# A change to a kernel

A Trainium2 kernel in raw Bass. Each change is traced through the code before it is run; then its result is given, and at the end why.

## The inputs

From the reference program:

~~~python
kernel_name = 'mk_adj_resnorm_d2_adj_256_8a5bd3'
~~~

The reference program's inputs, by name, type and shape:

~~~text
x: float32 [8, 2048, 256]
adj: int32 [2048, 2048]
L0_gnn_Wq: float32 [256, 256]
L0_gnn_bq: float32 [256]
L0_gnn_Wk: float32 [256, 256]
L0_gnn_bk: float32 [256]
L0_gnn_Wv: float32 [256, 256]
L0_gnn_bv: float32 [256]
L0_gnn_Wo: float32 [256, 256]
L0_gnn_bo: float32 [256]
L0_gnn_gamma: float32 [256]
L0_gnn_beta: float32 [256]
L1_gnn_W: float32 [256, 256]
L1_gnn_a: float32 [512, 1]
~~~

## The kernel

This version passes the check below. Parts that the changes do not touch are left out, as marked.

~~~python
from contextlib import ExitStack
import concourse.bass as bass
from concourse import mybir
ALU = mybir.AluOpType
ACT = mybir.ActivationFunctionType
F32 = mybir.dt.float32
F32R = mybir.dt.float32r
BF16 = mybir.dt.bfloat16
I32 = mybir.dt.int32
I8 = mybir.dt.int8
P = 128
HEADS = 4
CLIP = 10.0
EPS = 1e-5
ALPHA = 0.2
BIG = 1.0e38
CW = 512
RING = 8
LAG = 4
SEG = 256
def layer0(nc, x, xT, adjT, wqT, wkT, wvT, woT, bq, bk, bv, bo, gamma, beta, x1):
    B, N, F = x.shape
    KB = F // P
    DH = F // HEADS
    PAIRS = HEADS // 2
    JB = N // P
    NC = N // CW
    T = CW // P
    ROUNDS = NC * PAIRS
# ... lines 30 to 63 stand in the diff
        def sem(name):
            return ctx.enter_context(nc.semaphore(name))
        clip_hi = sb("clip_hi", [P, JB, N], I8)
        x_cols = sb("x_cols", [P, KB, N])
        k_split = sb("k_split", [P, HEADS, N], F32R)
        v_rows = sb("v_rows", [P, JB, F])
        q_hi = sb("q_hi", [P, 2, HEADS, CW], F32R)
        q_lo = sb("q_lo", [P, 2, HEADS, CW], F32R)
        probs = sb("probs", [P, RING, 2, CW])
        psums = sb("psums", [P, 2, 2, CW])
        inv_den = sb("inv_den", [P, 2, CW])
        seg_ctx = sb("seg_ctx", [P, 2, CW])
        ctx_t = sb("ctx_t", [P, 2, PAIRS, CW])
        x_rows = sb("x_rows", [P, 2, T, F])
        res = sb("res", [P, 2, T, F])
        wq = sb("wq", [P, KB, F])
        wk = sb("wk", [P, KB, F])
        wv = sb("wv", [P, KB, F])
        wo = sb("wo", [P, KB, F])
        bq_c = sb("bq_c", [P, PAIRS])
        bk_c = sb("bk_c", [P, PAIRS])
        bv_r = sb("bv_r", [P, F])
        bo_r = sb("bo_r", [P, F])
        gamma_r = sb("gamma_r", [P, F])
        beta_r = sb("beta_r", [P, F])
        ones = sb("ones", [P, HALF])
        bn = sb("bn", [P, 2, T, 6])
# ... lines 91 to 96 left out
        sc_ps = ctx.enter_context(nc.psum_tensor("sc_ps", [P, 2, 2, CW], F32))
        ctx_ps = ctx.enter_context(nc.psum_tensor("ctx_ps", [P, 2, CW], F32))
        den_ps = ctx.enter_context(nc.psum_tensor("den_ps", [P, CW], F32))
        prj_ps = ctx.enter_context(nc.psum_tensor("prj_ps", [P, CW], F32))
        s_w = sem("weights_loaded")
        s_adj = [sem(f"adj_loaded{i}") for i in range(4)]
        s_flag = sem("adj_flagged")
        s_ones = sem("ones_set")
        s_xT = sem("x_cols_loaded")
        s_x = [sem("x_rows_loaded0"), sem("x_rows_loaded1")]
        s_xfree = sem("x_rows_used")
        s_fill = sem("slot_filled")
        s_read = sem("slot_read")
        s_khi = sem("k_hi_ready")
        s_klo = sem("k_lo_ready")
        s_v = sem("v_ready")
        s_prj = sem("prj_filled")
        s_prjfree = sem("prj_read")
        s_qhi = sem("q_hi_ready")
        s_qlo = sem("q_lo_ready")
        s_exp = sem("probs_ready")
        s_pv = sem("context_added")
        s_pool = sem("segment_summed")
        s_den = sem("den_ready")
        s_ln = sem("den_logged")
        s_inv = sem("den_inverted")
        s_norm = sem("segment_normed")
        s_acc = sem("segment_added")
        s_xb = sem("x_plus_bo")
        s_xbeta = sem("x_plus_beta")
        s_bn = [sem("stats_1"), sem("stats_2")]
        s_ag = [sem("mean_var_1"), sem("mean_var_2")]
        s_ve = [sem("var_eps_1"), sem("var_eps_2")]
        s_pw = [sem("rstd_1"), sem("rstd_2")]
        s_rs = [sem("nmr_1"), sem("nmr_2")]
        s_n = [sem("normed_1"), sem("normed_2")]
        s_gam = sem("times_gamma")
        s_z = sem("plus_x")
        s_x1 = [sem("x1_stored0"), sem("x1_stored1")]
        def head_rows(hh):
            return slice(HALF * hh, HALF * hh + HALF)
        stage = probs[:, :, :, :].rearrange("p (s a) h i -> p s (a h i)", s=4).bitcast(I32)
        adj_v = adjT.rearrange("(q a p) (c i) -> c q p a i", p=P, a=4, i=CW)
        block = ctx.enter_context(nc.Block())
        @block.sync
        def _(sp):
            for w, d in ((wk, wkT), (wv, wvT), (wq, wqT), (wo, woT)):
                sp.dma_start(w[:, :, :], d.rearrange("(k p) o -> p k o", p=P)).then_inc(s_w, 16)
            sp.dma_start(x_cols[:, :, :], xT[0].rearrange("(k p) n -> p k n", p=P)).then_inc(s_xT, 16)
            for i in range(NC * 4):
                if i >= 4:
                    sp.wait_ge(s_flag, 2 * (i - 3))
# ... lines 149 to 179 stand in the diff
            pool.memset(minus_half[:, :], -0.5).then_inc(s_ones, 1)
            pool.wait_ge(s_ones, 2)
# ... lines 182 to 219 stand in the diff
                act.dma_start(t[:, :], d.partition_broadcast(P)).then_inc(s_w, 16)
            with nc.allow_non_contiguous_dma(reason="256 biases, once"):
                act.dma_start(bq_c[:, :], bq.rearrange("(k p) -> p k", p=P)).then_inc(s_w, 16)
# ... lines 223 to 275 stand in the diff
                    norm(b, NC - 2, t, 1)
# ... lines 277 to 282 stand in the diff
            pe.sem_inc(s_den, 2)
# ... lines 284 to 381 stand in the diff
            dve.sem_inc(s_prjfree, 1)
            dve.sem_inc(s_norm, 2)
# ... lines 384 to 546 stand in the diff
                offset(b, c - 1, 1)
                add_beta(b, c, 0)
                add_beta(b, c, 1)
# ... lines 550 to 557 stand in the diff
                    times_gamma(b, c, half)
# ... lines 559 to 567 stand in the diff
    JB = N // P
    NC = N // CW
    T = CW // P
    STEPS = NC * JB
    ERING = 8
    AHEAD = 3
    OUT_BANKS = 6
    TU, SU, WU = KB * NC, NC, JB
    USES = TU + SU + WU
    use_at = {u + 2 if u < TU + SU else 14 + (u - TU - SU) * 27 // JB: u for u in range(USES)}
    TAKEN = 4
    assert len(use_at) == USES and max(use_at) + TAKEN < STEPS - AHEAD
    assert NC * T == JB and B % 2 == 0 and B >= 4
    LATE = 3
    def max_at(j):
        return 21 + j * 27 // JB
    ROWS_AT = (53, 55, 57, 59)
    def count(b, per, n=0):
        i, s = b
        return i * (2 * per) + (s * per + n)
    def of_batch(d, b):
        i, s = b
        return d.rearrange("(i s) n f -> i s n f", s=2)[i + s // 2, s % 2]
    def following(b):
        return b[0], b[1] + 1
    def chunk_before(b, c):
        return (b, c - 1) if c else ((b[0], b[1] - 1), NC - 1)
    def run(engine, steps, prologue, tail):
        prologue()
        steps((0, 0), [0], False, True)
        with engine.Fori(0, B // 2 - 1) as i:
# ... lines 599 to 606 left out
    with ExitStack() as ctx:
        def sb(name, shape, dt=F32):
            return ctx.enter_context(nc.sbuf_tensor(name, shape, dt))
        def sem(name):
            return ctx.enter_context(nc.semaphore(name))
        mask = sb("mask", [P, JB, N], BF16)
        x_in = sb("x_in", [P, JB, F])
        x_cols = sb("x1_cols", [P, KB, N])
# ... lines 615 to 631 left out
        bn = sb("bn1", [P, T, 6])
# ... lines 633 to 640 left out
        stage = e[:, :, :].rearrange("p (s a) i -> p s (a i)", s=2).bitcast(I32)
        prep_ps = ctx.enter_context(nc.psum_tensor("prep_ps", [P, 2, CW], F32))
        out_ps = ctx.enter_context(nc.psum_tensor("out_ps", [P, OUT_BANKS, CW], F32))
        s_w = sem("b_weights_loaded")
        s_adj = [sem(f"b_adj_loaded{i}") for i in range(2)]
# ... lines 646 to 649 left out
        s_x = sem("x1_loaded")
# ... lines 651 to 670 left out
        s_bn = sem("b_stats")
        s_ag = sem("b_mean_var")
        s_ve = sem("b_var_eps")
        s_pw = sem("b_rstd")
        s_rs = sem("b_nmr")
# ... lines 676 to 717 left out
            def tail(b):
                store_chunk(b, NC - 1)
                for s in s_st:
                    sp.wait_ge(s, 16 + 16 * B * NC // 2)
# ... lines 722 to 745 left out
            def inverse_deviation(b, c):
                pool.wait_ge(s_ve, count(b, NC, c + 1))
                pool.tensor_tensor(rstd[:, :], var_eps[:, :], minus_half[:, :], ALU.pow).then_inc(s_pw, 1)
            def prologue():
                for j in range(JB):
                    if j % 4 == 0:
                        pool.wait_ge(s_mask, NC * (j // 4 + 1))
                    diag = mask[:, j, j * P:(j + 1) * P]
                    pool.affine_select(out=diag, in_=diag, compare_op=ALU.not_equal, fill=0.0,
                                       base=0, pattern=[[-1, P]], channel_multiplier=1).then_inc(s_diag, 1)
                reduce((0, 0))
# ... lines 757 to 763 left out
            def tail(b):
                residual(b, NC - 1)
                inverse_deviation(b, NC - 1)
# ... lines 767 to 814 left out
            def prologue():
                for u in range(USES):
                    take((0, 0), u)
                for n in range(AHEAD):
                    low_side((0, 0), n)
# ... lines 820 to 839 left out
            def tail(b):
                scale_h(b, NC - 1)
                exp_h(b, NC - 1)
                for t in range(T):
                    norm_h(b, NC - 1, t)
# ... lines 845 to 873 left out
            def prologue():
                for u in range(USES):
                    prepare((0, 0), u)
# ... lines 877 to 952 left out
            def invert(b, c):
                dve.wait_ge(s_mm, count(b, STEPS, ERING + (c + 1) * JB))
                for t in BANK_ORDER:
                    dve.reciprocal(rden[:, c % 2, t:t + 1], out_ps[:, bank(c, t), F:F + 1]).then_inc(s_rd, 1)
# ... lines 957 to 960 left out
            def stats(b, c, t):
                dve.wait_ge(s_r, count(b, NC, c + 1))
                dve.bn_stats(bn[:, t, :], h[:, c % 2, t, :]).then_inc(s_bn, 1)
            def variance(b, c):
                dve.wait_ge(s_bn, count(b, NC * T, T * (c + 1)))
                dve.memset(tick[:, :], 0.0)
                for t in range(T):
                    dve.bn_aggr(mv[:, t, :], bn[:, t, :]).then_inc(s_ag, 1)
                dve.wait_ge(s_ag, count(b, NC * T, T * (c + 1)))
                dve.tensor_scalar(var_eps[:, :], mv[:, :, 1], EPS, None, ALU.add).then_inc(s_ve, 1)
            def offset(b, c):
                dve.wait_ge(s_pw, count(b, NC, c + 1))
                dve.scalar_tensor_tensor(out=nmr[:, :], in0=mv[:, :, 0], scalar=-1.0, in1=rstd[:, :],
                                         op0=ALU.mult, op1=ALU.mult).then_inc(s_rs, 1)
# ... lines 975 to 1030 left out
            def tail(b):
                c = NC - 1
                invert(b, c)
                elu(b, c)
                for t in range(T):
                    stats(b, c, t)
                variance(b, c)
                offset(b, c)
            run(dve, steps, prologue, tail)
def build(nc, x, xT, adjT, wqT, wkT, wvT, woT, bq, bk, bv, bo, gamma, beta, W, a, out):
    x1 = nc.dram_tensor("x1", tuple(x.shape), F32, kind="Internal").ap()
# ... lines 1042 to 1065 left out
~~~

## The check

Each version is built for the chip and then run in the instruction-level simulator with its race detector on. The run must end, and the outputs must be finite and agree with the reference within bounds. A version can fail by a data race, a semaphore race, a deadlock, NaN or inf, wrong values, a read of memory that it has not written, or a refusal by the build. The simulator fills memory that was never written with NaN and refuses most reads of bytes that still belong to an earlier tile. The race detector takes semaphore waits and drains, with what follows from them, as order. Queue order serves between TensorE's matmuls and transposes, except in the row-tile case below; on another engine it does not order a compute instruction's write after an earlier compute instruction's read, whatever the distance. It also counts as data races, when nothing orders them, two engines on one PSUM bank and 32-partition quadrant, reads included; two matmuls from different row tiles of one tiling mode into one bank and quadrant; and two Pool instructions in which different Q7 cores both read or both write the same 16 partitions, the cores being counted from each operand's start partition. A wait on an engine's compute instruction covers its earlier compute instructions. Most reads of SBUF or PSUM bytes last written under another tensor's name are refused, padding included.

## Change 1, to the kernel above

~~~diff
--- before.py
+++ after.py
@@ -30,34 +30,48 @@
     STEPS = ROUNDS * JB
     HALF = P // 2
     LIM = CLIP * DH ** 0.5
-    KU = NC
-    VU = JB // T
-    USES = KU + VU + STEPS
     SJ = SEG // P
     SEGS = STEPS // SJ
     RSEGS = JB // SJ
     D_AT, I_AT, M_AT, A_AT = 5, 5, 7, 3
-    assert SJ == 2
-    PRJ = PAIRS * NC + T * NC
-    q_use, wo_use, count = {}, {}, 0
-    for p in range(PAIRS):
-        q_use[0, p] = count
-        count += 1
-    for c in range(NC):
+    VU = JB // 2
+    V_AHEAD = VU - 3
+    assert SJ == 2 and NC == 4 and JB == 16 and B >= 2
+    uses = {(0, 0): ("v", 5), (0, 1): ("k", 0, 1), (0, 3): ("v", 6), (0, 4): ("k", 1, 1), (0, 6): ("v", 7),
+            (0, 7): ("k", 2, 1), (0, 9): ("k", 3, 1), (1, 0): ("q", 1, 0), (1, 6): ("q", 1, 1)}
+    for c in range(1, NC):
         if c + 1 < NC:
-            q_use[c + 1, 0] = count
-            count += 1
-        if c >= 1:
-            for t in range(T):
-                wo_use[c - 1, t] = count
-                count += 1
-        if c + 1 < NC:
-            q_use[c + 1, 1] = count
-            count += 1
-    for t in range(T):
-        wo_use[NC - 1, t] = count
-        count += 1
-    assert count == PRJ
+            uses.update({(PAIRS * c + p, 0): ("q", c + 1, p) for p in range(PAIRS)})
+    uses.update({(PAIRS * c, 11 + t): ("o", t) for c in range(NC) for t in range(T)})
+    NEXT = {(6, 0): ("q", 0, 0), (6, 6): ("q", 0, 1), (7, 0): ("k", 0, 0), (7, 2): ("k", 1, 0),
+            (7, 4): ("k", 2, 0), (7, 6): ("k", 3, 0), (7, 8): ("v", 0), (7, 10): ("v", 1), (7, 12): ("v", 2),
+            (7, 14): ("v", 3), (7, 15): ("v", 4)}
+    order = sorted([*uses, *NEXT])
+    PRJ = len(order)
+    FIRST = len(NEXT)
+    LAST = B * PRJ
+    def count(b, per, n=0):
+        i, s = b
+        return i * per + (s * per + n)
+    def batch_of(d, b):
+        return d[b[0] + b[1]] if b[1] else d[b[0]]
+    def following(b):
+        return b[0], b[1] + 1
+    def back(b, n, per):
+        return (b, n) if n >= 0 else ((b[0], b[1] - 1), n + per)
+    def use_number(b, at, more):
+        skipped = 0 if more else sum(other < at for other in NEXT)
+        return count(b, PRJ, FIRST + order.index(at) - skipped)
+    def run(engine, prologue, chunk, tail):
+        prologue()
+        for c in range(2):
+            chunk((0, 0), c, c, True)
+        with engine.Fori(0, B - 1) as i:
+            for s, c in ((0, 2), (0, 3), (1, 0), (1, 1)):
+                chunk((i, s), c, 2, True)
+        for c in (2, 3):
+            chunk((B - 1, 0), c, 2, False)
+        tail((B - 1, 0))
     with ExitStack() as ctx:
         def sb(name, shape, dt=F32):
             return ctx.enter_context(nc.sbuf_tensor(name, shape, dt))
@@ -149,31 +163,27 @@
                 sp.dma_start(stage[:, i % 4, :].rearrange("p (a i) -> p a i", a=4),
                              adj_v[i // 4, i % 4]).then_inc(s_adj[i % 4], 16)
             def load_rows(b, c):
-                sp.wait_ge(s_xfree, b * NC + c + 1)
-                sp.dma_start(x_rows[:, c % 2, :, :], x[b, c * CW:(c + 1) * CW, :]
+                sp.wait_ge(s_xfree, count(b, NC, c + 1))
+                sp.dma_start(x_rows[:, c % 2, :, :], batch_of(x, b)[c * CW:(c + 1) * CW, :]
                              .rearrange("(t p) f -> p t f", p=P)).then_inc(s_x[c % 2], 16)
             def store_x1(b, c):
-                sp.wait_ge(s_n[1], (b * NC + c) * T + T)
-                sp.dma_start(x1[b, c * CW:(c + 1) * CW, :].rearrange("(t p) f -> p t f", p=P),
+                sp.wait_ge(s_n[1], count(b, NC * T, (c + 1) * T))
+                sp.dma_start(batch_of(x1, b)[c * CW:(c + 1) * CW, :].rearrange("(t p) f -> p t f", p=P),
                              res[:, c % 2, :, :]).then_inc(s_x1[c % 2], 16)
-            def batch(b, last):
-                load_rows(b, 0)
-                load_rows(b, 1)
-                load_rows(b, 2)
-                store_x1(b, 0)
-                load_rows(b, 3)
-                if not last:
-                    sp.wait_ge(s_prj, b * PRJ + q_use[NC - 1, 1] + 1)
-                    sp.dma_start(x_cols[:, :, :], xT[b + 1].rearrange("(k p) n -> p k n", p=P))\
-                      .then_inc(s_xT, 16)
-                store_x1(b, 1)
-                store_x1(b, 2)
-                store_x1(b, 3)
-            with sp.Fori(0, B - 1) as b:
-                batch(b, False)
-            batch(B - 1, True)
-            for s in s_x1:
-                sp.wait_ge(s, 16 + 16 * B * NC // 2)
+            def chunk(b, c, prev, more):
+                if prev == 2:
+                    store_x1(*back(b, c - 2, NC))
+                load_rows(b, c)
+                if c == 2 and more:
+                    sp.wait_ge(s_prj, use_number(b, (5, 0), more) + 1)
+                    sp.dma_start(x_cols[:, :, :], batch_of(xT, following(b))
+                                 .rearrange("(k p) n -> p k n", p=P)).then_inc(s_xT, 16)
+            def tail(b):
+                store_x1(b, NC - 2)
+                store_x1(b, NC - 1)
+                for s in s_x1:
+                    sp.wait_ge(s, 16 + 16 * B * NC // 2)
+            run(sp, lambda: None, chunk, tail)
         @block.gpsimd
         def _(pool):
             pool.memset(ones[:, :], 1.0).then_inc(s_ones, 1)
@@ -182,38 +192,40 @@
             pool.sem_inc(s_acc, 2)
             pool.sem_inc(s_pool, RING // SJ)
             def inverse_deviation(b, c, which):
-                pool.wait_ge(s_ve[which], b * NC + c + 1)
+                pool.wait_ge(s_ve[which], count(b, NC, c + 1))
                 pool.tensor_tensor(rstd[:, which, :], var_eps[:, which, :], minus_half[:, :], ALU.pow)\
                     .then_inc(s_pw[which], 1)
             def add_segment(b, q):
                 r, k = divmod(q, RSEGS)
                 c, p = divmod(r, PAIRS)
-                pool.wait_ge(s_norm, 2 + b * SEGS + q + 1)
-                pool.wait_ge(s_acc, 2 + b * SEGS + q)
+                pool.wait_ge(s_norm, count(b, SEGS, 2 + q + 1))
+                pool.wait_ge(s_acc, count(b, SEGS, 2 + q))
                 if k == 0:
                     pool.sem_inc(s_acc, 1)
                     return
                 pool.tensor_tensor(ctx_t[:, c % 2, p, :], ctx_t[:, c % 2, p, :], seg_ctx[:, q % 2, :],
                                    ALU.add).then_inc(s_acc, 1)
-            with pool.Fori(0, B) as b:
-                for q in range(SEGS):
-                    r, k = divmod(q, RSEGS)
-                    c, p = divmod(r, PAIRS)
-                    pool.wait_ge(s_den, b * SEGS + q + 1)
-                    pool.wait_ge(s_exp, b * STEPS + SJ * (q + 1))
-                    pool.tensor_tensor(psums[:, q % 2, :, :], probs[:, (SJ * q) % RING, :, :],
-                                       probs[:, (SJ * q + 1) % RING, :, :], ALU.add).then_inc(s_pool, 1)
-                    if q >= A_AT:
-                        add_segment(b, q - A_AT)
-                    if k == 1 and p == 1 and c >= 1:
-                        inverse_deviation(b, c - 1, 0)
-                    if k == 1 and p == 0 and c >= 2:
-                        inverse_deviation(b, c - 2, 1)
+            def chunk(b, c, prev, more):
+                for p in range(PAIRS):
+                    for k in range(RSEGS):
+                        q = (PAIRS * c + p) * RSEGS + k
+                        pool.wait_ge(s_den, count(b, SEGS, q + 1))
+                        pool.wait_ge(s_exp, count(b, STEPS, SJ * (q + 1)))
+                        pool.tensor_tensor(psums[:, q % 2, :, :], probs[:, (SJ * q) % RING, :, :],
+                                           probs[:, (SJ * q + 1) % RING, :, :], ALU.add).then_inc(s_pool, 1)
+                        if prev or q >= A_AT:
+                            add_segment(*back(b, q - A_AT, SEGS))
+                        if k == 1 and p == 1 and prev:
+                            inverse_deviation(*back(b, c - 1, NC), 0)
+                        if k == 1 and p == 0 and prev == 2:
+                            inverse_deviation(*back(b, c - 2, NC), 1)
+            def tail(b):
                 inverse_deviation(b, NC - 2, 1)
                 for q in range(SEGS - A_AT, SEGS):
                     add_segment(b, q)
                 inverse_deviation(b, NC - 1, 0)
                 inverse_deviation(b, NC - 1, 1)
+            run(pool, lambda: None, chunk, tail)
         @block.scalar
         def _(act):
             for t, d in ((bv_r, bv), (bo_r, bo), (gamma_r, gamma), (beta_r, beta)):
@@ -223,53 +235,66 @@
                 act.dma_start(bk_c[:, :], bk.rearrange("(k p) -> p k", p=P)).then_inc(s_w, 16)
             act.preload_act_table_set("natural_log_exp_and_others")
             act.wait_ge(s_w, 160)
-            def split_q_hi(b, c, p, k):
+            def k_hi(c, p):
+                for hh in range(2):
+                    r = head_rows(hh)
+                    act.activation(k_split[r, 2 * p + hh, c * CW:(c + 1) * CW], prj_ps[r, :], ACT.Identity,
+                                   bias=bk_c[r, p:p + 1]).then_inc(s_khi, 1)
+            def q_hi_part(c, p, k):
                 hh, d = ((0, 0), (0, 1), (1, 1), (1, 0))[k]
-                if k == 0:
-                    act.wait_ge(s_prj, b * PRJ + q_use[c, p] + 1)
                 r = head_rows(hh)
                 act.activation(q_hi[head_rows(d), c % 2, 2 * p + hh, :], prj_ps[r, :], ACT.Identity,
                                bias=bq_c[r, p:p + 1]).then_inc(s_qhi, 1)
             def norm(b, c, t, which):
                 if t == 0:
-                    act.wait_ge(s_rs[which], b * NC + c + 1)
+                    act.wait_ge(s_rs[which], count(b, NC, c + 1))
                     if which == 1:
-                        act.wait_ge(s_z, 2 * (b * NC + c) + 2)
+                        act.wait_ge(s_z, count(b, 2 * NC, 2 * c + 2))
                 act.activation(res[:, c % 2, t, :], res[:, c % 2, t, :], ACT.Identity,
                                scale=rstd[:, which, t:t + 1], bias=nmr[:, which, t:t + 1])\
                    .then_inc(s_n[which], 1)
             def invert(b, q):
-                act.wait_ge(s_den, 2 + b * SEGS + q + 1)
-                act.wait_ge(s_norm, b * SEGS + q + 1)
+                act.wait_ge(s_den, count(b, SEGS, 2 + q + 1))
+                act.wait_ge(s_norm, count(b, SEGS, q + 1))
                 act.activation(inv_den[:, q % 2, :], den_ps[:, :], ACT.Ln).then_inc(s_ln, 1)
-                act.wait_ge(s_ln, 1 + b * SEGS + q + 1)
+                act.wait_ge(s_ln, count(b, SEGS, 1 + q + 1))
                 act.activation(inv_den[:, q % 2, :], inv_den[:, q % 2, :], ACT.Exp, scale=-1.0)\
                    .then_inc(s_inv, 1)
-            with act.Fori(0, B) as b:
-                for c in range(NC):
-                    u = c
-                    act.wait_ge(s_fill, b * USES + u + 1)
-                    for h in range(HEADS):
-                        r = head_rows(h % 2)
-                        act.activation(k_split[r, h, c * CW:(c + 1) * CW], sc_ps[r, u % 2, h // 2, :],
-                                       ACT.Identity, bias=bk_c[r, h // 2:h // 2 + 1]).then_inc(s_khi, 1)
-                for p in range(PAIRS):
-                    for k in range(4):
-                        split_q_hi(b, 0, p, k)
-                for n in range(STEPS):
-                    r, j = divmod(n, JB)
-                    c, p = divmod(r, PAIRS)
-                    act.wait_ge(s_read, 2 + b * USES + KU + VU + n + 1)
-                    act.activation(probs[:, n % RING, :, :], probs[:, n % RING, :, :], ACT.Exp,
-                                   scale=DH ** -0.5).then_inc(s_exp, 1)
-                    if n >= I_AT and (n - I_AT) % SJ == 0:
-                        invert(b, (n - I_AT) // SJ)
-                    if c + 1 < NC and j <= 3:
-                        split_q_hi(b, c + 1, p, j)
-                    if c >= 1 and p == 1 and j in (4, 5, 7, 8):
-                        norm(b, c - 1, (4, 5, 7, 8).index(j), 0)
-                    if c >= 2 and p == 0 and j in (4, 5, 7, 8):
-                        norm(b, c - 2, (4, 5, 7, 8).index(j), 1)
+            def prologue():
+                for u, at in enumerate(NEXT):
+                    kind, *which = NEXT[at]
+                    act.wait_ge(s_prj, u + 1)
+                    if kind == "k":
+                        k_hi(*which)
+                    if kind == "q":
+                        for k in range(4):
+                            q_hi_part(*which, k)
+            def chunk(b, c, prev, more):
+                for r in (PAIRS * c, PAIRS * c + 1):
+                    for j in range(JB):
+                        p, n = r % PAIRS, r * JB + j
+                        act.wait_ge(s_read, count(b, STEPS, 2 + n + 1))
+                        act.activation(probs[:, n % RING, :, :], probs[:, n % RING, :, :], ACT.Exp,
+                                       scale=DH ** -0.5).then_inc(s_exp, 1)
+                        if (prev or n >= I_AT) and (n - I_AT) % SJ == 0:
+                            at, m = back(b, n - I_AT, STEPS)
+                            invert(at, m // SJ)
+                        for later in range(2):
+                            at = (r, j - later)
+                            if at in uses or more and at in NEXT:
+                                kind, *which = uses[at] if at in uses else NEXT[at]
+                                if kind in "kq" and later == 0:
+                                    act.wait_ge(s_prj, use_number(b, at, more) + 1)
+                                if kind == "k" and later == 0:
+                                    k_hi(*which)
+                                if kind == "q":
+                                    q_hi_part(*which, 2 * later)
+                                    q_hi_part(*which, 2 * later + 1)
+                        if prev and p == 1 and j in (4, 5, 7, 8):
+                            norm(*back(b, c - 1, NC), (4, 5, 7, 8).index(j), 0)
+                        if prev == 2 and p == 0 and j in (4, 5, 7, 8):
+                            norm(*back(b, c - 2, NC), (4, 5, 7, 8).index(j), 1)
+            def tail(b):
                 for q in range((STEPS - I_AT + 1) // SJ, SEGS):
                     invert(b, q)
                 for t in range(T):
@@ -277,6 +302,7 @@
                 for which in range(2):
                     for t in range(T):
                         norm(b, NC - 1, t, which)
+            run(act, prologue, chunk, tail)
         @block.tensor
         def _(pe):
             pe.sem_inc(s_pv, RING)
@@ -284,98 +310,108 @@
             pe.sem_inc(s_ln, 1)
             pe.wait_ge(s_w, 160)
             pe.wait_ge(s_ones, 1)
-            def project_q(b, c, p):
-                u = q_use[c, p]
-                pe.wait_ge(s_prjfree, b * PRJ + u + 1)
-                for k in range(KB):
-                    last = pe.matmul(prj_ps[:, :], wq[:, k, p * P:(p + 1) * P],
-                                     x_cols[:, k, c * CW:(c + 1) * CW], start=(k == 0), stop=(k == KB - 1))
-                last.then_inc(s_prj, 1)
-            def project_out(b, c, t):
-                u = wo_use[c, t]
-                pe.wait_ge(s_prjfree, b * PRJ + u + 1)
-                if t == 0:
-                    pe.wait_ge(s_acc, 2 + b * SEGS + PAIRS * RSEGS * (c + 1))
-                for k in range(KB):
-                    last = pe.matmul(prj_ps[:, 0:F], ctx_t[:, c % 2, k, t * P:(t + 1) * P], wo[:, k, :],
-                                     start=(k == 0), stop=(k == KB - 1))
+            def project(b, kind, which, number):
+                pe.wait_ge(s_prjfree, number + 1)
+                if kind == "k":
+                    c, p = which
+                    for k in range(KB):
+                        last = pe.matmul(prj_ps[:, :], wk[:, k, p * P:(p + 1) * P],
+                                         x_cols[:, k, c * CW:(c + 1) * CW], start=(k == 0), stop=(k == KB - 1))
+                if kind == "q":
+                    c, p = which
+                    for k in range(KB):
+                        last = pe.matmul(prj_ps[:, :], wq[:, k, p * P:(p + 1) * P],
+                                         x_cols[:, k, c * CW:(c + 1) * CW], start=(k == 0), stop=(k == KB - 1))
+                if kind == "v":
+                    g, = which
+                    for t in range(2):
+                        for k in range(KB):
+                            last = pe.matmul(prj_ps[:, t * F:(t + 1) * F],
+                                             x_cols[:, k, (2 * g + t) * P:(2 * g + t + 1) * P], wv[:, k, :],
+                                             start=(k == 0), stop=(k == KB - 1))
+                if kind == "o":
+                    (at, c), t = b, which[0]
+                    if t == 0:
+                        pe.wait_ge(s_acc, count(at, SEGS, 2 + PAIRS * RSEGS * (c + 1)))
+                    for k in range(KB):
+                        last = pe.matmul(prj_ps[:, 0:F], ctx_t[:, c % 2, k, t * P:(t + 1) * P], wo[:, k, :],
+                                         start=(k == 0), stop=(k == KB - 1))
                 last.then_inc(s_prj, 1)
             def scores(b, n):
                 r, j = divmod(n, JB)
                 c, p = divmod(r, PAIRS)
-                u = KU + VU + n
                 if j == 0:
-                    pe.wait_ge(s_qlo, b * 8 * NC + 8 * c + 4 * (p + 1))
-                    pe.wait_ge(s_qhi, b * 8 * NC + 8 * c + 4 * (p + 1))
-                pe.wait_ge(s_read, b * USES + u + 1)
+                    pe.wait_ge(s_qlo, count(b, 8 * NC, 8 * c + 4 * (p + 1)))
+                    pe.wait_ge(s_qhi, count(b, 8 * NC, 8 * c + 4 * (p + 1)))
+                    if c == 0:
+                        pe.wait_ge(s_khi, count(b, 4 * NC, 2 * NC * (p + 1)))
+                        pe.wait_ge(s_klo, count(b, 4 * NC, 2 * NC * (p + 1)))
+                pe.wait_ge(s_read, count(b, STEPS, n + 1))
                 for hh in range(2):
                     h = 2 * p + hh
                     lhs = k_split[:, h, j * P:(j + 1) * P]
-                    pe.matmul(sc_ps[:, u % 2, hh, :], lhs, q_hi[:, c % 2, h, :], start=True, stop=False)
-                    last = pe.matmul(sc_ps[:, u % 2, hh, :], lhs, q_lo[:, c % 2, h, :],
+                    pe.matmul(sc_ps[:, n % 2, hh, :], lhs, q_hi[:, c % 2, h, :], start=True, stop=False)
+                    last = pe.matmul(sc_ps[:, n % 2, hh, :], lhs, q_lo[:, c % 2, h, :],
                                      start=False, stop=True)
                 last.then_inc(s_fill, 1)
             def context(b, n):
                 r, j = divmod(n, JB)
                 p, q = r % PAIRS, n // SJ
+                if r == 0 and j % 2 == 0:
+                    pe.wait_ge(s_v, count(b, VU, j // 2 + 1))
                 if n % SJ == 0:
-                    pe.wait_ge(s_norm, b * SEGS + q + 1)
-                pe.wait_ge(s_exp, b * STEPS + n + 1)
+                    pe.wait_ge(s_norm, count(b, SEGS, q + 1))
+                pe.wait_ge(s_exp, count(b, STEPS, n + 1))
                 for hh in range(2):
                     h = 2 * p + hh
                     last = pe.matmul(ctx_ps[head_rows(hh), q % 2, :], v_rows[:, j, h * DH:(h + 1) * DH],
                                      probs[:, n % RING, hh, :], start=(n % SJ == 0), stop=(n % SJ == SJ - 1))
                 last.then_inc(s_pv, 1)
             def denominator(b, q):
-                pe.wait_ge(s_pool, RING // SJ + b * SEGS + q + 1)
-                pe.wait_ge(s_ln, b * SEGS + q + 1)
+                pe.wait_ge(s_pool, count(b, SEGS, RING // SJ + q + 1))
+                pe.wait_ge(s_ln, count(b, SEGS, q + 1))
                 for hh in range(2):
                     last = pe.matmul(den_ps[head_rows(hh), :], ones[:, :], psums[:, q % 2, hh, :],
                                      start=True, stop=True)
                 last.then_inc(s_den, 1)
-            with pe.Fori(0, B) as b:
-                pe.wait_ge(s_xT, 16 * b + 16)
-                for c in range(NC):
-                    u = c
-                    pe.wait_ge(s_read, b * USES + u + 1)
-                    for p in range(PAIRS):
-                        for k in range(KB):
-                            last = pe.matmul(sc_ps[:, u % 2, p, :], wk[:, k, p * P:(p + 1) * P],
-                                             x_cols[:, k, c * CW:(c + 1) * CW],
-                                             start=(k == 0), stop=(k == KB - 1))
-                    last.then_inc(s_fill, 1)
-                for g in range(VU):
-                    u = KU + g
-                    pe.wait_ge(s_read, b * USES + u + 1)
-                    v_ps = sc_ps[:, u % 2, :, :].rearrange("p h (t f) -> p (h t) f", f=F)
-                    for t in range(T):
-                        for k in range(KB):
-                            last = pe.matmul(v_ps[:, t, :], x_cols[:, k, (g * T + t) * P:(g * T + t + 1) * P],
-                                             wv[:, k, :], start=(k == 0), stop=(k == KB - 1))
-                    last.then_inc(s_fill, 1)
-                for p in range(PAIRS):
-                    project_q(b, 0, p)
-                pe.wait_ge(s_khi, 4 * NC * (b + 1))
-                pe.wait_ge(s_klo, 4 * NC * (b + 1))
-                pe.wait_ge(s_v, VU * (b + 1))
-                for n in range(STEPS):
-                    r, j = divmod(n, JB)
-                    c, p = divmod(r, PAIRS)
-                    scores(b, n)
-                    if n >= LAG:
-                        context(b, n - LAG)
-                    if c + 1 < NC and j == 0:
-                        project_q(b, c + 1, p)
-                    if n >= D_AT and (n - D_AT) % SJ == 0:
-                        denominator(b, (n - D_AT) // SJ)
-                    if c >= 1 and p == 0 and 11 <= j <= 14:
-                        project_out(b, c - 1, j - 11)
+            def prologue():
+                pe.wait_ge(s_xT, 16)
+                for u, at in enumerate(NEXT):
+                    kind, *which = NEXT[at]
+                    project(None, kind, which, u)
+            def chunk(b, c, prev, more):
+                for r in (PAIRS * c, PAIRS * c + 1):
+                    for j in range(JB):
+                        n = r * JB + j
+                        scores(b, n)
+                        if prev or n >= LAG:
+                            context(*back(b, n - LAG, STEPS))
+                        if (prev or n >= D_AT) and (n - D_AT) % SJ == 0:
+                            at, m = back(b, n - D_AT, STEPS)
+                            denominator(at, m // SJ)
+                        at = (r, j)
+                        if at in NEXT and more:
+                            kind, *which = NEXT[at]
+                            if at == (6, 0):
+                                pe.wait_ge(s_xT, count(b, 16, 32))
+                            project(b, kind, which, use_number(b, at, more))
+                        if at in uses:
+                            kind, *which = uses[at]
+                            if kind != "o":
+                                project(b, kind, which, use_number(b, at, more))
+                            elif prev:
+                                project(back(b, c - 1, NC), kind, which, use_number(b, at, more))
+                            elif which[0] == 0:
+                                pe.wait_ge(s_prjfree, use_number(b, at, more) + 1)
+                                pe.sem_inc(s_prj, T)
+            def tail(b):
                 for n in range(STEPS - LAG, STEPS):
                     context(b, n)
                 for q in range((STEPS - D_AT + 1) // SJ, SEGS):
                     denominator(b, q)
                 for t in range(T):
-                    project_out(b, NC - 1, t)
+                    project((b, NC - 1), "o", (t,), LAST + t)
+            run(pe, prologue, chunk, tail)
         @block.vector
         def _(dve):
             dve.sem_inc(s_read, 2)
@@ -384,163 +420,169 @@
             dve.sem_inc(s_xfree, 2)
             for s in s_x1:
                 dve.sem_inc(s, 16)
-            for i in range(NC * 4):
-                c, q = divmod(i, 4)
-                dve.wait_ge(s_adj[i % 4], 16 * (i // 4 + 1))
-                piece = stage[:, i % 4, :]
-                dve.tensor_scalar(piece, piece, 0, int(2 * LIM), ALU.not_equal, ALU.mult).then_inc(s_flag, 1)
-                dve.wait_ge(s_flag, 2 * i + 1)
-                dve.tensor_scalar(clip_hi[:, 4 * q:4 * q + 4, c * CW:(c + 1) * CW],
-                                  piece.rearrange("p (a i) -> p a i", a=4), -LIM, None, ALU.add)\
-                   .then_inc(s_flag, 1)
-            dve.wait_ge(s_flag, 2 * NC * 4)
-            dve.wait_ge(s_w, 160)
-            def split_q_lo(b, c, p, k):
+            def k_lo(b, c, p):
+                dve.wait_ge(s_khi, count(b, 4 * NC, 2 * NC * p + 2 * (c + 1)))
+                for hh in range(2):
+                    r, o, h = head_rows(hh), head_rows(1 - hh), 2 * p + hh
+                    dve.scalar_tensor_tensor(
+                        out=k_split[o, h, c * CW:(c + 1) * CW], in0=prj_ps[r, :], scalar=bk_c[r, p:p + 1],
+                        in1=k_split[r, h, c * CW:(c + 1) * CW].bitcast(F32),
+                        op0=ALU.add, op1=ALU.subtract).then_inc(s_klo, 1)
+                dve.wait_ge(s_klo, count(b, 4 * NC, 2 * NC * p + 2 * (c + 1)))
+                dve.sem_inc(s_prjfree, 1)
+            def q_lo_part(b, c, p, k):
                 hh, d = ((0, 0), (0, 1), (1, 1), (1, 0))[k]
                 r = head_rows(hh)
                 if k == 0:
-                    dve.wait_ge(s_qhi, b * 8 * NC + 8 * c + 4 * (p + 1))
+                    dve.wait_ge(s_qhi, count(b, 8 * NC, 8 * c + 4 * (p + 1)))
                 dve.scalar_tensor_tensor(out=q_lo[head_rows(d), c % 2, 2 * p + hh, :], in0=prj_ps[r, :],
                                          scalar=bq_c[r, p:p + 1],
                                          in1=q_hi[r, c % 2, 2 * p + hh, :].bitcast(F32),
                                          op0=ALU.add, op1=ALU.subtract).then_inc(s_qlo, 1)
                 if k == 3:
-                    dve.wait_ge(s_qlo, b * 8 * NC + 8 * c + 4 * (p + 1))
+                    dve.wait_ge(s_qlo, count(b, 8 * NC, 8 * c + 4 * (p + 1)))
                     dve.sem_inc(s_prjfree, 1)
+            def take_v(b, g, number):
+                dve.wait_ge(s_prj, number + 1)
+                dve.tensor_tensor(v_rows[:, 2 * g:2 * g + 2, :],
+                                  prj_ps[:, :].rearrange("p (t f) -> p t f", f=F),
+                                  bv_r[:, None, :].broadcast_to([P, 2, F]), ALU.add).then_inc(s_v, 1)
+                dve.wait_ge(s_v, count(b, VU, g + 1))
+                dve.sem_inc(s_prjfree, 1)
             def normalise(b, q):
                 r, k = divmod(q, RSEGS)
                 c, p = divmod(r, PAIRS)
-                dve.wait_ge(s_inv, b * SEGS + q + 1)
-                dve.wait_ge(s_pv, RING + b * STEPS + SJ * (q + 1))
+                dve.wait_ge(s_inv, count(b, SEGS, q + 1))
+                dve.wait_ge(s_pv, count(b, STEPS, RING + SJ * (q + 1)))
                 if k == 0:
                     to = ctx_t[:, c % 2, p, :]
                 else:
-                    dve.wait_ge(s_acc, b * SEGS + q + 1)
+                    dve.wait_ge(s_acc, count(b, SEGS, q + 1))
                     to = seg_ctx[:, q % 2, :]
                 dve.tensor_tensor(to, ctx_ps[:, q % 2, :], inv_den[:, q % 2, :], ALU.mult).then_inc(s_norm, 1)
             def add_bo(b, c, half):
-                g = b * NC + c
                 two = slice(2 * half, 2 * half + 2)
                 if half == 0:
-                    dve.wait_ge(s_x[c % 2], 16 * (b * (NC // 2) + c // 2 + 1))
-                    dve.wait_ge(s_x1[c % 2], 16 * (b * (NC // 2) + c // 2 + 1))
+                    dve.wait_ge(s_x[c % 2], count(b, 16 * (NC // 2), 16 * (c // 2 + 1)))
+                    dve.wait_ge(s_x1[c % 2], count(b, 16 * (NC // 2), 16 * (c // 2 + 1)))
                 dve.tensor_tensor(res[:, c % 2, two, :], x_rows[:, c % 2, two, :],
                                   bo_r[:, None, :].broadcast_to([P, 2, F]), ALU.add).then_inc(s_xb, 1)
             def add_beta(b, c, half):
-                g = b * NC + c
                 two = slice(2 * half, 2 * half + 2)
-                dve.wait_ge(s_xb, 2 * g + 2)
+                dve.wait_ge(s_xb, count(b, 2 * NC, 2 * c + 2))
                 dve.tensor_tensor(x_rows[:, c % 2, two, :], x_rows[:, c % 2, two, :],
                                   beta_r[:, None, :].broadcast_to([P, 2, F]), ALU.add).then_inc(s_xbeta, 1)
-            def add_projection(b, c, t):
-                u = b * PRJ + wo_use[c, t]
-                dve.wait_ge(s_prj, u + 1)
-                dve.wait_ge(s_xb, 2 * (b * NC + c) + 2)
+            def add_projection(b, c, t, number):
+                dve.wait_ge(s_prj, number + 1)
+                dve.wait_ge(s_xb, count(b, 2 * NC, 2 * c + 2))
                 dve.tensor_tensor(res[:, c % 2, t, :], prj_ps[:, 0:F], res[:, c % 2, t, :], ALU.add)\
                    .then_inc(s_prjfree, 1)
-            def stats(b, c, t, which):
-                g = b * NC + c
-                if which == 0:
-                    dve.wait_ge(s_prjfree, 1 + b * PRJ + wo_use[c, t] + 1)
-                else:
-                    dve.wait_ge(s_z, 2 * g + 1 + t // 2)
-                dve.bn_stats(bn[:, which, t, :], res[:, c % 2, t, :]).then_inc(s_bn[which], 1)
-            def aggregate(b, c, which):
-                dve.wait_ge(s_bn[which], T * (b * NC + c + 1))
+                dve.wait_ge(s_prjfree, 1 + number + 1)
+                dve.bn_stats(bn[:, 0, t, :], res[:, c % 2, t, :]).then_inc(s_bn[0], 1)
+            def stats(b, c, t):
+                dve.wait_ge(s_z, count(b, 2 * NC, 2 * c + 1 + t // 2))
+                dve.bn_stats(bn[:, 1, t, :], res[:, c % 2, t, :]).then_inc(s_bn[1], 1)
+            def variance(b, c, which):
+                dve.wait_ge(s_bn[which], count(b, NC * T, T * (c + 1)))
                 dve.memset(tick[:, :], 0.0)
                 for t in range(T):
                     dve.bn_aggr(mv[:, which, t, :], bn[:, which, t, :]).then_inc(s_ag[which], 1)
-            def variance(b, c, which):
-                g = b * NC + c
-                aggregate(b, c, which)
-                dve.wait_ge(s_ag[which], T * g + T)
+                dve.wait_ge(s_ag[which], count(b, NC * T, T * (c + 1)))
                 dve.tensor_scalar(var_eps[:, which, :], mv[:, which, :, 1], EPS, None, ALU.add)\
                    .then_inc(s_ve[which], 1)
             def offset(b, c, which):
-                dve.wait_ge(s_pw[which], b * NC + c + 1)
+                dve.wait_ge(s_pw[which], count(b, NC, c + 1))
                 dve.scalar_tensor_tensor(out=nmr[:, which, :], in0=mv[:, which, :, 0], scalar=-1.0,
                                          in1=rstd[:, which, :], op0=ALU.mult, op1=ALU.mult)\
                    .then_inc(s_rs[which], 1)
             def times_gamma(b, c, half):
-                g = b * NC + c
                 two = slice(2 * half, 2 * half + 2)
-                dve.wait_ge(s_n[0], T * g + 2 * (half + 1))
+                dve.wait_ge(s_n[0], count(b, NC * T, T * c + 2 * (half + 1)))
                 dve.tensor_tensor(res[:, c % 2, two, :], res[:, c % 2, two, :],
                                   gamma_r[:, None, :].broadcast_to([P, 2, F]), ALU.mult).then_inc(s_gam, 1)
             def add_x(b, c, half):
-                g = b * NC + c
                 two = slice(2 * half, 2 * half + 2)
-                dve.wait_ge(s_gam, 2 * g + 1 + half)
-                dve.wait_ge(s_xbeta, 2 * g + 1 + half)
+                dve.wait_ge(s_gam, count(b, 2 * NC, 2 * c + 1 + half))
+                dve.wait_ge(s_xbeta, count(b, 2 * NC, 2 * c + 1 + half))
                 dve.tensor_tensor(res[:, c % 2, two, :], res[:, c % 2, two, :],
                                   x_rows[:, c % 2, two, :], ALU.add).then_inc(s_z, 1)
                 if half == 1:
-                    dve.wait_ge(s_z, 2 * g + 2)
+                    dve.wait_ge(s_z, count(b, 2 * NC, 2 * c + 2))
                     dve.sem_inc(s_xfree, 1)
-            with dve.Fori(0, B) as b:
-                for c in range(NC):
-                    u = c
-                    for h in range(HEADS):
-                        r, o = head_rows(h % 2), head_rows(1 - h % 2)
-                        dve.wait_ge(s_khi, b * 4 * NC + 4 * c + h + 1)
+            def prologue():
+                dve.wait_ge(s_w, 160)
+                for u, at in enumerate(NEXT):
+                    kind, *which = NEXT[at]
+                    if kind == "k":
+                        k_lo((0, 0), *which)
+                    if kind == "q":
+                        for k in range(4):
+                            q_lo_part((0, 0), *which, k)
+                    if kind == "v":
+                        take_v((0, 0), *which, u)
+                for i in range(NC * 4):
+                    c, q = divmod(i, 4)
+                    dve.wait_ge(s_adj[i % 4], 16 * (i // 4 + 1))
+                    piece = stage[:, i % 4, :]
+                    dve.tensor_scalar(piece, piece, 0, int(2 * LIM), ALU.not_equal, ALU.mult).then_inc(s_flag, 1)
+                    dve.wait_ge(s_flag, 2 * i + 1)
+                    dve.tensor_scalar(clip_hi[:, 4 * q:4 * q + 4, c * CW:(c + 1) * CW],
+                                      piece.rearrange("p (a i) -> p a i", a=4), -LIM, None, ALU.add)\
+                       .then_inc(s_flag, 1)
+                dve.wait_ge(s_flag, 2 * NC * 4)
+            def chunk(b, c, prev, more):
+                for r in (PAIRS * c, PAIRS * c + 1):
+                    for j in range(JB):
+                        p, n = r % PAIRS, r * JB + j
+                        dve.wait_ge(s_fill, count(b, STEPS, n + 1))
+                        dve.wait_ge(s_pv, count(b, STEPS, n + 1))
+                        if n % SJ == 0:
+                            dve.wait_ge(s_pool, count(b, SEGS, n // SJ + 1))
                         dve.scalar_tensor_tensor(
-                            out=k_split[o, h, c * CW:(c + 1) * CW], in0=sc_ps[r, u % 2, h // 2, :],
-                            scalar=bk_c[r, h // 2:h // 2 + 1],
-                            in1=k_split[r, h, c * CW:(c + 1) * CW].bitcast(F32),
-                            op0=ALU.add, op1=ALU.subtract).then_inc(s_klo, 1)
-                    dve.wait_ge(s_klo, b * 4 * NC + 4 * c + 4)
-                    dve.sem_inc(s_read, 1)
-                for g in range(VU):
-                    u = KU + g
-                    dve.wait_ge(s_fill, b * USES + u + 1)
-                    dve.tensor_tensor(v_rows[:, T * g:T * g + T, :],
-                                      sc_ps[:, u % 2, :, :].rearrange("p h (t f) -> p (h t) f", f=F),
-                                      bv_r[:, None, :].broadcast_to([P, T, F]), ALU.add).then_inc(s_v, 1)
-                    dve.wait_ge(s_v, b * VU + g + 1)
-                    dve.sem_inc(s_read, 1)
-                for p in range(PAIRS):
-                    for k in range(4):
-                        split_q_lo(b, 0, p, k)
-                for n in range(STEPS):
-                    r, j = divmod(n, JB)
-                    c, p = divmod(r, PAIRS)
-                    u = KU + VU + n
-                    dve.wait_ge(s_fill, b * USES + u + 1)
-                    dve.wait_ge(s_pv, b * STEPS + n + 1)
-                    if n % SJ == 0:
-                        dve.wait_ge(s_pool, b * SEGS + n // SJ + 1)
-                    dve.scalar_tensor_tensor(
-                        out=probs[:, n % RING, :, :], in0=sc_ps[:, u % 2, :, :], scalar=-LIM,
-                        in1=clip_hi[:, j, c * CW:(c + 1) * CW][:, None, :].broadcast_to([P, 2, CW]),
-                        op0=ALU.max, op1=ALU.min).then_inc(s_read, 1)
-                    if n >= M_AT and (n - M_AT) % SJ == 0:
-                        normalise(b, (n - M_AT) // SJ)
-                    if c + 1 < NC and j in (4, 5):
-                        split_q_lo(b, c + 1, p, 2 * (j - 4))
-                        split_q_lo(b, c + 1, p, 2 * (j - 4) + 1)
-                    if c >= 1 and p == 0:
-                        if j in (0, 1):
-                            add_bo(b, c - 1, j)
-                        if j == 3 and c >= 2:
-                            offset(b, c - 2, 1)
-                        if 12 <= j <= 15:
-                            add_projection(b, c - 1, j - 12)
-                            stats(b, c - 1, j - 12, 0)
-                        if j == 15:
-                            variance(b, c - 1, 0)
-                    if c >= 1 and p == 1:
-                        if j in (0, 1):
-                            add_beta(b, c - 1, j)
-                        if j == 3:
-                            offset(b, c - 1, 0)
-                        if j in (12, 13):
-                            times_gamma(b, c - 1, j - 12)
-                        if j in (13, 14):
-                            add_x(b, c - 1, j - 13)
-                        if j == 15:
-                            for t in range(T):
-                                stats(b, c - 1, t, 1)
-                            variance(b, c - 1, 1)
+                            out=probs[:, n % RING, :, :], in0=sc_ps[:, n % 2, :, :], scalar=-LIM,
+                            in1=clip_hi[:, j, c * CW:(c + 1) * CW][:, None, :].broadcast_to([P, 2, CW]),
+                            op0=ALU.max, op1=ALU.min).then_inc(s_read, 1)
+                        if (prev or n >= M_AT) and (n - M_AT) % SJ == 0:
+                            at, m = back(b, n - M_AT, STEPS)
+                            normalise(at, m // SJ)
+                        for later in (3, 2, 1, 0):
+                            at = (r, j - later)
+                            if at in uses or more and at in NEXT:
+                                kind, *which = uses[at] if at in uses else NEXT[at]
+                                of = b if at in uses and uses[at][0] in "kvq" else following(b)
+                                if kind == "v" and later == 0:
+                                    take_v(of, *which, use_number(b, at, more))
+                                if kind == "k" and later == 1:
+                                    k_lo(of, *which)
+                                if kind == "q" and later >= 2:
+                                    q_lo_part(of, *which, 2 * (later - 2))
+                                    q_lo_part(of, *which, 2 * (later - 2) + 1)
+                        before = back(b, c - 1, NC)
+                        if prev and p == 0:
+                            if j in (0, 1):
+                                add_bo(*before, j)
+                            if j == 3 and prev == 2:
+                                offset(*back(b, c - 2, NC), 1)
+                            if 12 <= j <= 15:
+                                add_projection(*before, j - 12, use_number(b, (r, j - 1), more))
+                            if j == 15:
+                                variance(*before, 0)
+                        if not prev and (r, j) == (0, 12):
+                            dve.sem_inc(s_prjfree, T)
+                        if prev and p == 1:
+                            if j in (0, 1):
+                                add_beta(*before, j)
+                            if j == 3:
+                                offset(*before, 0)
+                            if j in (12, 13):
+                                times_gamma(*before, j - 12)
+                            if j in (13, 14):
+                                add_x(*before, j - 13)
+                            if j == 15:
+                                for t in range(T):
+                                    stats(*before, t)
+                                variance(*before, 1)
+            def tail(b):
                 c = NC - 1
                 add_bo(b, c, 0)
                 add_bo(b, c, 1)
@@ -550,8 +592,7 @@
                 for q in range((STEPS - M_AT + 1) // SJ, SEGS):
                     normalise(b, q)
                 for t in range(T):
-                    add_projection(b, c, t)
-                    stats(b, c, t, 0)
+                    add_projection(b, c, t, LAST + t)
                 variance(b, c, 0)
                 offset(b, c, 0)
                 for half in range(2):
@@ -559,9 +600,10 @@
                 for half in range(2):
                     add_x(b, c, half)
                 for t in range(T):
-                    stats(b, c, t, 1)
+                    stats(b, c, t)
                 variance(b, c, 1)
                 offset(b, c, 1)
+            run(dve, prologue, chunk, tail)
 def layer1(nc, x1, adjT, W, a, out):
     B, N, F = x1.shape
     KB = F // P
~~~

### Trace

1. Hunks in order.
 - Setup: `q_use`/`wo_use` are replaced by tables `uses` and `NEXT`, `PRJ`, `FIRST`, `LAST`, and helpers `count`, `back`, `use_number`, `run`.
 - SP: per-chunk row loads and stores, and an `x_cols` reload at c == 2.
 - Pool: same work per chunk, carried across batches by `back`.
 - ACT: `k_hi` and `q_hi_part` read `prj_ps`; K leaves `sc_ps`.
 - PE: one `project` into `prj_ps` for k, q, v and o; `sc_ps` slot becomes n % 2.
 - DVE: `k_lo`, `q_lo_part` and `take_v` read `prj_ps`; adjacency flags move after the first projections; statistics are folded into `add_projection`.

2. Numbering. `uses` has 9 k/q/v entries in r = 0 and 1, 4 q entries at (2,0), (3,0), (4,0), (5,0), and 16 o entries: 29. `NEXT` has 11, so PRJ = 40 and FIRST = 11. The prologue takes numbers 0..10 in dict order, which is also sorted order. Batch 0: (0,0) is 11, (0,9) is 17, (0,11..14) are 18..21, (1,0) is 22, (5,0) is 35, (6,0) is 36, (7,15) is 50; batch 1 begins at 51 = 40 + 11. In the last batch, (6,11) has index 27 with 2 skipped, giving (B-1)*40 + 36, which follows (5,0) directly. (6,14) gives B*40 - 1, and the tail begins at `LAST` = B*40. No gap.

3. Loop split. `run` does (0,0) c = 0, 1 with prev 0, 1; then for each i, c = 2, 3 of i and c = 0, 1 of i+1; then c = 2, 3 of B-1. Can `back` reach index -1? With b = (i,0) only c = 2, 3 occur, so n - 7 stays positive. With (i,1), c = 0 it yields (i,0). At the first chunk `before` is computed, but it is used only under `prev`. `following` is used with s = 0 in c = 2, 3. All indices are in range.

4. The missing o use of batch 0. PE at (0,11) waits `s_prjfree` >= 19: 1 initial plus 18 frees, numbers 0..17, the last at DVE (0,10) from `k_lo`. It then does `sem_inc(s_prj, T)`, giving 22. DVE at (0,12) adds 4, giving 23, and (1,0) waits for 23. Could the 4 let an earlier wait through? DVE's step 12 waits `s_fill`, and PE's step-12 scores follow PE's wait at (0,11). The increments are ordered.

5. `prj_ps` is one bank with one user at a time. q: ACT waits `s_prj`; DVE part 0 waits all four `s_qhi`; the free comes after `s_qlo`. k: DVE waits `s_khi` >= 8p + 2(c+1), so both ACT halves are finished before DVE reads. v and o are read by DVE only. PE's next project waits the free. No two engines meet in the bank. For v, two accumulation groups share the bank: t = 1 with start clears bits over the bank, but t = 0 is already complete; the Trainium skill's PSUM page says bits are cleared, not data.

6. `k_split` rewriting while scores run. NEXT k entries are (c, 0), heads 0 and 1, projected from (7,0). Their last readers are scores of r = 6, earlier on PE; a wait on the projection's `s_prj` covers those, since the skill's TensorE page says matmuls complete in program order. Heads 2 and 3 are rewritten at (0,1), (0,4), (0,7), (0,9), after r = 7's scores. Readers wait: r = 0 for 8 in `s_khi` and `s_klo`, r = 1 for 16. The production order p = 0 then p = 1 agrees with `2 * NC * p + 2 * (c + 1)`.

7. `q_hi`/`q_lo` slot c % 2. q(0,0) at (6,0) overwrites slot 0 heads 0, 1, last read at r = 4; q(0,1) at (6,6) overwrites heads last read at r = 5. q(1,0) at (1,0) overwrites slot 1, read at the earlier batch's r = 6; q(1,1) at (1,6), at r = 7. q(2,p) at (2,0) and (3,0) follow r = 0 and 1. ACT writes at j, j+1 and DVE at j+2, j+3. Each write follows `s_prj`.

8. `v_rows` has one copy, and r = 7's context still reads it. Project v0 at (7,8) follows context j = 4 and writes j = 0, 1. v1 at 10 follows j = 6 and writes 2, 3. v2 at 12 follows j = 8 and writes 4, 5. v3 at 14 follows j = 10 and writes 6, 7. v4 at 15 follows j = 11 and writes 8, 9. v5 at (0,0) follows j = 12 and writes 10, 11. v6 at (0,3) follows j = 15. DVE's `s_prj` wait covers those contexts. The next readers wait `s_v` >= 8b + j//2 + 1, in production order.

9. `x_cols`. SP waits for (5,0), the last reader of batch b, before the reload; PE waits 16i + 32 at (6,0), one initial load plus i+1 reloads. SP gets there after `store_x1(b,0)` (ACT, r = 4) and `load_rows(b,2)` (`s_xfree` 4b+3, given at r = 3). Neither needs (6,0).

10. Is there a cycle of waits? DVE step n with `take_v` waits for PE step n. PE there needs context(n-4): `s_exp` from ACT step n-4, and `s_norm` from normalise at DVE step n-1. At odd n the denominator needs pool's sum with exps to n-4 and ACT's Ln from step n-2. At (0,3) that is segment 63 and the Ln of segment 62 at ACT step 1; ACT's own k wait there needs PE (0,1), which needs DVE step 0's free. At (7,15), v4 needs v3's free at DVE step 14. For o, PE step 12 needs `add_projection` 0 at DVE step 12, whose scores PE has already issued. `offset` at j = 3 needs pool at k = 1, which needs exp j = 3, and DVE has already issued its `s_read`. These chains all run backwards.

11. Rows and residual across batches. `load_rows(1,0)` waits `s_xfree` >= 5: 2 + chunks 0, 1, 2. `add_bo` of (1,0) waits `s_x1[0]` >= 48: 16 plus the stores of (0,0) and (0,2); the latter is issued in SP's chunk (1,0), a chunk earlier than that wait. `ctx_t` slot reuse follows `add_projection`'s `s_prj` waits on DVE. rstd rewriting by Pool follows `s_exp`, which covers the earlier ACT norm reads.

12. `stage` aliases `probs`. The flag loop now follows the projections, but still ends with `dve.wait_ge(s_flag, 2 * NC * 4)` before the first probs write. SP loads weights and `x_cols` before any `s_flag` wait, so the projections can proceed. `sc_ps`: scores wait `s_read` >= n+1 against 2 initial; ACT waits n+3. These agree.

13. Tail. Total frees before it are 11 + 29 + (B-1)*40 = 40B, plus 1 initial, so the wait for LAST + 1 passes. SP's last stores follow the ACT tail's norms. A few tail lines are left out, but the diff does not alter them.

14. No fault was found. The riskiest new access is `take_v` overwriting `v_rows` under r = 7's contexts; `dve.wait_ge(s_prj, number + 1)` closes it, with a margin of three or more rows. The forecast is a pass, with the residual risk in an order missed at the batch boundary.

Verdict before the run: it passes the check (chance of passing: 86 in 100).

### Result

The version passed the check.

## Why change 1 passed

A near version failed with a semaphore race:

~~~text
SemaphoreRace: PE (I-3296) increments semaphore 116:prj_filled from 18 to 22 and is not ordered after Activation (I-1350)'s wait for it >= 18, which can be met by PE (I-3273) (incremented it to 18) and also by this update: on hardware the wait may pass after either.
~~~

From that version to this one (the hunks that bear on the fault; 7 others are left out):

~~~diff
--- before.py
+++ after.py
@@ -394,12 +395,13 @@
                             if at == (6, 0):
                                 pe.wait_ge(s_xT, count(b, 16, 32))
-                            project(b, kind, which, use_number(b, at))
+                            project(b, kind, which, use_number(b, at, more))
                         if at in uses:
                             kind, *which = uses[at]
                             if kind != "o":
-                                project(b, kind, which, use_number(b, at))
+                                project(b, kind, which, use_number(b, at, more))
                             elif prev:
-                                project(back(b, c - 1, NC), kind, which, use_number(b, at))
+                                project(back(b, c - 1, NC), kind, which, use_number(b, at, more))
                             elif which[0] == 0:
+                                pe.wait_ge(s_prjfree, use_number(b, at, more) + 1)
                                 pe.sem_inc(s_prj, T)
             def tail(b):
~~~

The fragile place is the first chunk, where there is no out projection and PE stands in for four uses with `pe.sem_inc(s_prj, T)`, raising `s_prj` from 18 to 22. The use before it is number 17, ("k", 3, 1) at (0,9), for which ACT waits `s_prj` >= 18.

The line that keeps this right is `pe.wait_ge(s_prjfree, use_number(b, at, more) + 1)`, here a wait for 19: one initial increment plus frees of numbers 0 to 17. The last free comes from `k_lo` on DVE. It waits on `s_khi`, which ACT raises only after its wait for 18, so PE's bump follows that wait.

The near version lacked this line. Its message names PE (I-3296) raising `prj_filled` from 18 to 22 and Activation (I-1350) waiting for >= 18, a wait that I-3273 or the bump could meet.

The deciding rule, taken from the message, is that an increment able to meet a wait that did not count it must be ordered after that wait, or after the increments that the wait counted. The Trainium skill's PSUM page supports the hazard: a sequencer-only increment can fire while a matmul is still in flight, so the bump is not ordered behind I-3273's completion. On a chip this is not run.

The trace in hindsight. The forecast was right. Step 4 decided it: it found the wait for 19, though it asked only about the `s_prjfree` bump and never named ACT's wait for `s_prj` >= 18; step 5's chain through `s_khi` supplies that link. Step 14 is false in "with a margin of three or more rows": v5 at (0,0) follows context j = 12 and writes rows 10 and 11, a margin of one; v4 and v6 have two. The order still holds through `dve.wait_ge(s_prj, number + 1)`. Step 13 is false in "A few tail lines are left out": every tail line of `layer0` stands in the kernel listing or in the diff. Its count of frees holds. The pass settles, in the simulator, step 14's doubt about the batch boundary.

To carry over. When a bare semaphore increment stands in for skipped work in a shared producer count, check for every earlier wait on that count which it could meet that the wait, or the increments that the wait counted, are ordered before it, for instance through the consumer's free.
